# A change to a kernel

A Trainium2 kernel in Tile for eight cores. Each change is traced through the code before it is run; then its result is given, and at the end why.

## The inputs

From the reference program:

~~~python
kernel_name = 'mk_conv_preact_d1_conv_nchw256_20b66c'
_drawn_inputs = setup_float32
def setup_float32(seed: int = 0):
    np.random.seed(seed)
    _w = jnp.asarray
    def _rec_inputs():
        import jax
        import jax.numpy as jnp
        _gk = jax.random.key(0)
        x = -2.928e-05 + 0.1 * jax.random.normal(jax.random.fold_in(_gk, 1), (4, 256, 64, 64), jnp.float32)
        return x
    x = _rec_inputs()
    def _L0_conv_setup():
        import jax, jax.numpy as jnp
        import numpy as np
        B, C, H, W = (4, 256, 64, 64)
        CI = C // 2
        EPS = 1e-05
        key = jax.random.key(0)
        ks = jax.random.split(key, 3)
        return {'x': jax.random.normal(ks[0], (B, C, H, W), dtype=jnp.float32) * 0.1, 'g_w': jax.random.normal(ks[1], (CI, C), dtype=jnp.float32) * 0.05, 'g_b': jnp.zeros((CI,), dtype=jnp.float32), 'W_w': jax.random.normal(ks[2], (C, CI), dtype=jnp.float32) * 0.05, 'W_b': jnp.zeros((C,), dtype=jnp.float32), 'gamma': jnp.ones((C,), dtype=jnp.float32), 'beta': jnp.zeros((C,), dtype=jnp.float32)}
    _L0_conv_all = _L0_conv_setup()
    _L0_conv_in = {k: v for k, v in _L0_conv_all.items() if k in ('g_w', 'g_b', 'W_w', 'W_b', 'gamma', 'beta', )}
    del _L0_conv_all
    return {
        "x": x,
        "L0_conv_g_w": _L0_conv_in["g_w"],
        "L0_conv_g_b": _L0_conv_in["g_b"],
        "L0_conv_W_w": _L0_conv_in["W_w"],
        "L0_conv_W_b": _L0_conv_in["W_b"],
        "L0_conv_gamma": _L0_conv_in["gamma"],
        "L0_conv_beta": _L0_conv_in["beta"],
    }
def setup_float32(seed=0):
    import zlib
    import numpy as np
    out = dict(_drawn_inputs(seed))
    spreads = {'L0_conv_g_b': (0.0, 0.1),
     'L0_conv_W_b': (0.0, 0.1),
     'L0_conv_gamma': (1.0, 0.2),
     'L0_conv_beta': (0.0, 0.1)}
    factors = {}
    for name, (base, spread) in spreads.items():
        noise = np.random.default_rng([zlib.crc32(name.encode()), seed]).standard_normal(out[name].shape)
        drawn = base * np.exp(spread * noise) if base else spread * noise
        out[name] = jnp.asarray(drawn.astype(out[name].dtype))
    for name, factor in factors.items():
        out[name] = (out[name] * factor).astype(out[name].dtype)
    return out
def setup_inputs():
    return {k: jnp.asarray(v).astype(jnp.bfloat16) for k, v in setup_float32(0).items()}
~~~

## The kernel

This version passes the check below.

~~~python
import numpy as np
import concourse.bass as bass
from concourse import mybir
from concourse.libnrt import get_dma_mask_from_physical, logical_to_physical_core_id, PhysicalAddress
F32 = mybir.dt.float32
BF = mybir.dt.bfloat16
AF = mybir.ActivationFunctionType
ALU = mybir.AluOpType
AX = mybir.AxisListType
PS = bass.MemoryType.PSUM
POOL = mybir.EngineType.Pool
NP = 4096
NTOT = 4 * NP
S_SH, T_SH, N_MID = 46.0, -34.0, 256.0
N_LO, N_HI = 156.0, 386.0
HALF = 0.5 + 2.0 ** -8
CROSS = {0: (4, 6), 1: (5, 7), 2: (4, 6), 3: (5, 7)}
def input_shard_spec():
    return {}
def kernel(tc, ins, outs):
    nc = tc.nc
    x, out = ins["x"], outs[0]
    xv = x.rearrange("b (h p) y w -> p b h (y w)", p=128)
    ov = out.rearrange("b (h p) y w -> p b h (y w)", p=128)
    with tc.tile_pool(name="keep", bufs=1) as kp, tc.tile_pool(name="wk", bufs=2) as wk, \
            tc.tile_pool(name="sm", bufs=4) as sm, \
            tc.tile_pool(name="pf", bufs=2, space=PS) as pf, \
            tc.tile_pool(name="pa", bufs=4, space=PS) as pa:
        def ftile():
            return pf.tile([128, 1024], F32, name="f", tag="f")
        def atile():
            return pa.tile([128, 512], F32, name="acc", tag="acc")
        pid = nc.partition_id()
        batch = pid // 2
        half = pid % 2
        nhalf = (pid + 1) % 2
        xs = kp.tile([128, 2, NP], BF, name="xs")
        chunks = [(0, 512), (512, 512), (1024, 512), (1536, 256), (1792, 256)]
        for c0, w in chunks:
            nc.sync.dma_start(out=xs[:, :, c0:c0 + w], in_=xv[:, bass.ds(batch, 1), :, bass.ds(half * 2048 + c0, w)])
        gwr = kp.tile([128, 256], BF, name="gwr")
        nc.sync.dma_start(out=gwr[:], in_=ins["L0_conv_g_w"][:, :])
        wwr = kp.tile([128, 2, 128], BF, name="wwr")
        nc.sync.dma_start(out=wwr[:], in_=ins["L0_conv_W_w"].rearrange("(h p) c -> p h c", p=128))
        gb2 = kp.tile([128, 2, 2], BF, name="gb2")
        nc.sync.dma_start(out=gb2[:, 0, :], in_=ins["L0_conv_gamma"].rearrange("(h p) -> p h", p=128))
        nc.sync.dma_start(out=gb2[:, 1, :], in_=ins["L0_conv_beta"].rearrange("(h p) -> p h", p=128))
        xr = kp.tile([128, 2, 2, NP], BF, name="xr")
        cs = kp.tile([128, 2, 128], F32, name="cs")
        nc.gpsimd.memset(cs[:, 0], 0.0625)
        nc.gpsimd.memset(cs[:, 1], 1.0)
        cgv = cs[:, 0].rearrange("p (j i) -> p j i", i=8)
        nc.gpsimd.affine_select(cgv, cgv, pattern=[[-8, 16], [0, 8]], compare_op=ALU.is_ge, fill=0.0, base=0, channel_multiplier=1)
        nc.gpsimd.affine_select(cgv, cgv, pattern=[[8, 16], [0, 8]], compare_op=ALU.is_ge, fill=0.0, base=7, channel_multiplier=-1)
        cg = kp.tile([128, 128], BF, name="cg")
        nc.gpsimd.tensor_scalar(cg[:], cs[:, 0], 2.0, None, op0=ALU.mult)
        nc.gpsimd.affine_select(cs[:, 1], cs[:, 1], pattern=[[-1, 128]], compare_op=ALU.is_equal, fill=0.0, base=0, channel_multiplier=1)
        idb = kp.tile([128, 128], BF, name="idb")
        nc.gpsimd.tensor_copy(idb[:], cs[:, 1])
        mhalf = kp.tile([128, 128], BF, name="mhalf")
        nc.gpsimd.memset(mhalf[:], -HALF)
        eps = kp.tile([128, 1], F32, name="eps")
        nc.vector.memset(eps[:], 1e-5)
        oneb = kp.tile([128, 1], BF, name="oneb")
        nc.vector.memset(oneb[:], 1.0)
        mh = kp.tile([128, 8], F32, name="mh")
        nc.vector.memset(mh[:], -0.5)
        wbias = kp.tile([128, 1], F32, name="wbias")
        nc.vector.memset(wbias[:], T_SH - N_MID / 2)
        st = kp.tile([128, 5, 6], F32, name="st")
        sa = kp.tile([128, 6], F32, name="sa")
        nc.vector.memset(sa[:, 5:6], 1e-5)
        p1s = atile()
        warm = ftile()
        def keep_warm(n):
            for _ in range(n):
                nc.tensor.matmul(warm[:, 0:512], cg[:], xs[:, 1, 0:512], start=True, stop=True)
        mv = kp.tile([128, 2, 3], F32, name="mv")
        bm = kp.tile([128, 2], F32, name="bm")
        gwT = kp.tile([128, 2, 128], BF, name="gwT")
        WT = kp.tile([128, 2, 128], BF, name="WT")
        mvall = kp.tile([128, 8, 6], F32, name="mvall")
        nc.gpsimd.memset(mvall[:], 0.0)
        with tc.manual_schedule(engines={mybir.EngineType.PE}):
            for i, (c0, w) in enumerate(chunks):
                nc.vector.bn_stats(st[:, i, :], xs[:, 0, c0:c0 + w])
                junk = wk.tile([128, 512], BF, name="junk", tag="T", bufs=9)
                nc.scalar.activation(junk[:, :w], xs[:, 1, c0:c0 + w], AF.Square, scale=2048.0 ** -0.5, accum_out=sa[:, i:i + 1])
                for c in range(c0, c0 + w, 256):
                    nc.tensor.matmul(p1s[:, 0:256], cg[:], xs[:, 1, c:c + 256], start=(c == 0), stop=(c == 1792))
            junk = wk.tile([128, 512], BF, name="junk", tag="T", bufs=9)
            nc.scalar.activation(junk[:, 0:256], p1s[:, 0:256], AF.Identity, scale=1.0 / 2048, accum_out=mv[:, 1, 0:1])
            nc.vector.bn_aggr(bm[:], st[:].rearrange("p k s -> p (k s)"))
            nc.vector.tensor_reduce(mv[:, 1, 2:3], sa[:], axis=AX.X, op=ALU.add)
            nc.vector.tensor_copy(mv[:, 0, 0:1], bm[:, 0:1])
            nc.vector.tensor_scalar(bm[:, 1:2], bm[:, 1:2], 1e-5, None, op0=ALU.add)
            nc.vector.tensor_scalar(mv[:, :, 1], mv[:, :, 0], -1.0, None, op0=ALU.mult)
            mv_ins = nc.vector.scalar_tensor_tensor(mv[:, 0, 2:3], bm[:, 0:1], bm[:, 0:1], bm[:, 1:2], op0=ALU.mult, op1=ALU.add)
            with tc.issue_after(mv_ins.ins):
                nc.vector.memset(xs[:, 0, 2048::512], 0.0)
            for h in range(2):
                pt = atile()
                ptb = pt[:].bitcast(BF)
                nc.tensor.transpose(ptb[:, :128], gwr[:, h * 128:(h + 1) * 128], idb[:])
                nc.tensor.transpose(ptb[:, 128:256], wwr[:, h, :], idb[:])
                nc.scalar.copy(gwT[:, h, :], ptb[:, :128])
                nc.scalar.copy(WT[:, h, :], ptb[:, 128:256])
            keep_warm(6)
            with tc.collective(replica_groups=[list(range(8))], shared_outs=[mvall[:]], sems=1) as cc:
                cc.remote_dma_broadcast_einops(mvall[:], mv[:].rearrange("p h s -> p (h s)"), remote_sem=cc.sems[0], repeat="R p f -> S p R f")
                cc.wait_inc(cc.sems[0], 16, acquire=[mvall[:]], expected_ns=2000)
            pg = atile()
            for t in range(2):
                nc.tensor.matmul(pg[:, 0:6], cs[:, 0], mvall[:, bass.ds(batch * 2 + t, 1), :].rearrange("p b s -> p (b s)"), start=(t == 0), stop=(t == 1))
            keep_warm(6)
        ab = kp.tile([128, 2, 2], F32, name="ab")
        va = kp.tile([128, 2], F32, name="va")
        nms = kp.tile([128, 2, 2], F32, name="nms")
        nm = nms[:, :, 0]
        pgo = pg[:, 0:6].rearrange("p (h s) -> p h s", h=2)
        nc.vector.tensor_copy(nms[:], pgo[:, :, 1:3])
        for h in range(2):
            nc.vector.scalar_tensor_tensor(va[:, h:h + 1], pgo[:, h, 0:1], nm[:, h:h + 1], nms[:, h, 1:2], op0=ALU.mult, op1=ALU.add)
        nc.gpsimd.tensor_tensor(ab[:, 0, :], va[:], mh[:, 0:2], ALU.pow)
        ab_ins = nc.vector.tensor_tensor(ab[:, 1, :], nm, ab[:, 0, :], ALU.mult)
        for k, (c_even, c_odd) in enumerate(((2048, 512), (2560, 0), (3072, 1536), (3584, 1024))):
            tc.keep_in_program_order(nc.sync.dma_start(
                out=xs[:, :, 2048 + k * 512:2560 + k * 512],
                in_=xv[:, bass.ds(batch, 1), :, bass.ds(nhalf * (c_even - c_odd) + c_odd, 512)]))
        for h in range(2):
            tc.keep_in_program_order(nc.sync.dma_start(out=xr[:, 0, h, :], in_=xv[:, 1, h, :]))
        loads = [(1, h, 0) for h in range(2)]
        for h in range(2):
            tc.keep_in_program_order(nc.sync.dma_start(out=xr[:, 1, h, 2048:4096], in_=xv[:, 2, h, 2048:4096]))
        UP = kp.tile([128, 16384], BF, name="UP")
        u = UP[:, 0:8192].rearrange("p (h n) -> p h n", h=2)
        phr = UP[:, 8192:12288].bitcast(F32)
        nn = kp.tile([128, 16], F32, name="nn")
        wcol = kp.tile([128, 16], F32, name="wcol")
        gk = kp.tile([128, 32, 132], BF, name="gk")
        gkf = gk[:].rearrange("p k c -> p (k c)").bitcast(F32).rearrange("p (k c) -> p k c", c=66)
        rbv = gkf[:, :, 65]
        nc.gpsimd.memset(gk[:, 0:16, 129:130], 0.0)
        def prelude(g):
            u2 = xr[:, 1, :, :]
            if g == 0:
                for k in range(2):
                    sl = slice(k * 512, (k + 1) * 512)
                    for h in range(2):
                        nc.vector.tensor_scalar(u[:, h, sl], xs[:, h, sl], nm[:, h:h + 1], ab[:, 0, h:h + 1], op0=ALU.add, op1=ALU.mult)
                    for h in range(2):
                        if h == 0 and k == 1:
                            nc.vector.tensor_tensor(u2[:, h, sl], u[:, h, sl], u[:, h, sl], ALU.mult)
                        else:
                            nc.scalar.activation(u2[:, h, sl], xs[:, h, sl], AF.Square, scale=ab[:, 0, h:h + 1], bias=ab[:, 1, h:h + 1])
                return
            sl = slice(g * 1024, (g + 1) * 1024)
            for h in range(2):
                nc.gpsimd.tensor_scalar(u[:, h, sl], xs[:, h, sl], nm[:, h:h + 1], ab[:, 0, h:h + 1], op0=ALU.add, op1=ALU.mult)
            if g == 1:
                for h in range(2):
                    nc.gpsimd.tensor_tensor(u2[:, h, sl], u[:, h, sl], u[:, h, sl], ALU.mult)
                nc.gpsimd.tensor_tensor(u2[:, 0, sl], u2[:, 0, sl], u2[:, 1, sl], ALU.add)
        def halves(g):
            return (0, 1) if g == 0 else (0,)
        def norms(g, ks=(0, 8)):
            u2 = xr[:, 1, :, g * 1024:(g + 1) * 1024]
            pn = atile()
            for k in range(*ks):
                for h in halves(g):
                    nc.tensor.matmul(pn[:, k:k + 1], u2[:, h, k * 128:(k + 1) * 128], oneb[:], start=(h == 0), stop=(h == halves(g)[-1]))
            ts = slice(g * 8 + ks[0], g * 8 + ks[1])
            nc.vector.tensor_scalar(rbv[:, ts], pn[:, ks[0]:ks[1]], -HALF, S_SH, op0=ALU.mult, op1=ALU.add)
            nc.vector.tensor_scalar(nn[:, ts], pn[:, ks[0]:ks[1]], N_HI, None, op0=ALU.min)
            nc.scalar.activation(wcol[:, ts], nn[:, ts], AF.Exp, bias=wbias[:], scale=HALF)
            nc.vector.tensor_copy(gk[:, ts, 128:129], wcol[:, ts].unsqueeze(2))
        def shifts(g, ks=(0, 1)):
            u2 = xr[:, 1, :, g * 1024:(g + 1) * 1024]
            for k in ks:
                f = atile()
                for h in halves(g):
                    nc.tensor.matmul(f[:], mhalf[:], u2[:, h, k * 512:(k + 1) * 512], start=(h == 0), stop=(h == halves(g)[-1]))
                (nc.vector.tensor_copy if (g, k) == (0, 0) else nc.scalar.copy)(phr[:, g * 1024 + k * 512:g * 1024 + (k + 1) * 512], f[:])
        def values(g):
            for k4 in range(2):
                f = atile()
                t4 = g * 8 + k4 * 4
                for k in range(4):
                    for h in range(2):
                        nc.tensor.matmul(f[:, k * 128:(k + 1) * 128], u[:, h, (t4 + k) * 128:(t4 + k + 1) * 128], gwT[:, h, :], start=(h == 0), stop=(h == 1))
                nc.vector.tensor_tensor(gk[:, t4:t4 + 4, 0:128], f[:].rearrange("p (k c) -> p k c", k=4),
                                        wcol[:, t4:t4 + 4].unsqueeze(2).broadcast_to([128, 4, 128]), ALU.mult)
        for g in range(2):
            prelude(g)
        psend = kp.tile([128, 16, 129], F32, name="psend")
        precv = kp.tile([128, 16, 129], F32, name="precv")
        yT = kp.tile([128, 4, 512], BF, name="yT")
        ws = kp.tile([128, 62], F32, name="ws")
        wsr = ws[:, 0:60].rearrange("p (h k s) -> p h k s", h=2, s=6)
        wsall = kp.tile([128, 8, 62], F32, name="wsall")
        T = {}
        def qkdiag(j, keys, low, early=False):
            e = wk.tile([128, 10, 128], BF, name="e", tag="e3" if j == 3 else "e", bufs=1 if j == 3 else 8)
            t = wk.tile([128, 10, 128], BF, name="T", bufs=9)
            base = (0, 4, 7, 9)
            for tt in range(2):
                f = ftile()
                fs = wk.tile([128, 2, 512], F32, name="fs", tag="fs")
                for i in range(2):
                    k0 = j * 512 + (tt * 2 + i) * 128
                    for h in range(2):
                        nc.tensor.matmul(f[:, i * 512 + (tt * 2 + i) * 128:(i + 1) * 512], u[:, h, k0:k0 + 128], u[:, h, k0:(j + 1) * 512],
                                         start=(h == 0), stop=(h == 1))
                if early and tt == 0:
                    yield
                for i in range(2):
                    r = tt * 2 + i
                    k0, c0 = j * 512 + r * 128, r * 128
                    fr = f[:, i * 512 + c0:(i + 1) * 512]
                    nc.vector.tensor_tensor(fs[:, i, c0:], fr, phr[:, k0:(j + 1) * 512], ALU.add)
                    nc.scalar.activation(e[:, base[r]:base[r] + 4 - r, :].rearrange("p c n -> p (c n)"), fs[:, i, c0:], AF.Exp, bias=rbv[:, j * 4 + r:j * 4 + r + 1])
                    keys.append((j * 4 + r, lambda q, r=r: e[:, base[r] + q - r, :], tuple(range(r, 4))))
                if tt == 1:
                    nc.sync.dma_start_transpose(out=t[:, 0:9], in_=e[:, 0:9].rearrange("p c n -> p (c n)"))
                yield
            for c in range(1, 4):
                low.append((j * 4 + c, lambda q, c=c: t[:, base[q] + c - q, :], tuple(range(c))))
        def qkb(j, b, keys):
            cj = slice(j * 512, (j + 1) * 512)
            e = wk.tile([128, 4, 512], BF, name="e", bufs=8)
            for tt in range(2):
                f = ftile()
                for i in range(2):
                    k0 = b * 512 + (tt * 2 + i) * 128
                    for h in range(2):
                        nc.tensor.matmul(f[:, i * 512:(i + 1) * 512], u[:, h, k0:k0 + 128], u[:, h, cj], start=(h == 0), stop=(h == 1))
                fs = wk.tile([128, 2, 512], F32, name="fs", tag="fs")
                nc.vector.tensor_tensor(fs[:], f[:].rearrange("p (i n) -> p i n", i=2),
                                        phr[:, cj].unsqueeze(1).broadcast_to([128, 2, 512]), ALU.add)
                for i in range(2):
                    kt = b * 4 + tt * 2 + i
                    nc.scalar.activation(e[:, tt * 2 + i, :], fs[:, i, :], AF.Exp, bias=rbv[:, kt:kt + 1])
                if tt == 0:
                    yield
            t = wk.tile([128, 4, 4, 128], BF, name="T", bufs=9)
            nc.sync.dma_start_transpose(out=t[:].rearrange("p q c r -> p (q c) r"), in_=e[:].rearrange("p t n -> p (t n)"))
            T[(j, b)] = t
            keys += [(b * 4 + t_, lambda q, e=e, t_=t_: e[:, t_, q * 128:(q + 1) * 128], (0, 1, 2, 3)) for t_ in range(4)]
            if (j, b) in ((0, 2), (0, 3)):
                lb, lh, lk = loads.pop(0)
                lsl = slice(lk * 2048, (lk + 1) * 2048)
                tc.keep_in_program_order(nc.sync.dma_start(out=xr[:, lb, lh, lsl], in_=xv[:, lb + 1, lh, lsl]))
            yield
        def mix(gen, *work):
            mm = [w for ws_ in work for w in ws_]
            for n in (len(mm) // 2, len(mm)):
                next(gen)
                while mm and n > 0:
                    mm.pop(0)()
                    n -= 1
            for w in mm:
                w()
            for _ in gen:
                pass
        def tkeys(j, only=None):
            keys = []
            for (a, b), t in T.items():
                if b == j and only in (None, a):
                    keys += [(a * 4 + c, lambda q, t=t, c=c: t[:, q, c, :], (0, 1, 2, 3)) for c in range(4)]
            return keys
        def av(keys, acc, first, last, qs=(0, 1, 2, 3)):
            mm = [(kt, q, lhs) for kt, lhs, kq in keys for q in kq if q in qs]
            calls = []
            for n, (kt, q, lhs) in enumerate(mm):
                start = first and all(m[1] // 2 != q // 2 for m in mm[:n])
                stop = last and all(m[1] // 2 != q // 2 for m in mm[n + 1:])
                calls.append(lambda kt=kt, q=q, lhs=lhs, start=start, stop=stop: nc.tensor.matmul(
                    acc[q // 2][:, (q % 2) * 256:(q % 2) * 256 + 129], lhs(q), gk[:, kt, :129], start=start, stop=stop))
            return calls
        def run(calls):
            for c in calls:
                c()
        def aview(a):
            return a[:].rearrange("p (q c) -> p q c", q=2)[:, :, 0:129]
        stat_no = [0]
        def divide(j, n=4, q0=0, eng=None):
            z = precv[:, j * 4 + q0:j * 4 + q0 + n, :]
            rd = sm.tile([128, 4, 1], F32, name="rd")
            tc.keep_in_program_order(nc.vector.reciprocal(rd[:, :n], z[:, :, 128:129]))
            y = wk.tile([128, 4, 128], BF, name="y", bufs=3)
            if eng is nc.vector:
                nc.vector.tensor_tensor(y[:, :n], z[:, :, 0:128], rd[:, :n].broadcast_to([128, n, 128]), ALU.mult)
            else:
                for q in range(n):
                    nc.scalar.activation(y[:, q, :], z[:, q, 0:128], AF.Copy, scale=rd[:, q, :])
            return y
        def project(j, y, n=4, q0=0, eng=None):
            f = atile()
            fb = f[:].bitcast(BF)
            for q in range(n):
                nc.tensor.transpose(fb[:, q * 128:(q + 1) * 128], y[:, q, :], idb[:])
            yt = yT[:, j, q0 * 128:(q0 + n) * 128]
            (nc.vector.tensor_copy if eng is nc.vector else nc.scalar.copy)(yt, fb[:, 0:n * 128])
        def stats(j, n=4, q0=0):
            yt = yT[:, j, q0 * 128:(q0 + n) * 128]
            f = ftile()
            for h in range(2):
                nc.tensor.matmul(f[:, h * 512:h * 512 + n * 128], WT[:, h, :], yt, start=True, stop=True)
            for h in range(2):
                nc.vector.bn_stats(wsr[:, h, stat_no[0], :], f[:, h * 512:h * 512 + n * 128])
            stat_no[0] += 1
        yall = UP[:].rearrange("p (s r n) -> p s r n", s=4, r=8)
        def arms():
            for arm in tc.SwitchCoreId([POOL], n=128):
                log = arm.logical
                base = log - log % 8
                def to(r):
                    me = logical_to_physical_core_id(log, 0)
                    ph = logical_to_physical_core_id(base + r, 0)
                    pa_ = PhysicalAddress.from_phys(ph)
                    mask = 0xFFFF if ph == me else get_dma_mask_from_physical(me, ph)
                    return dict(pid=pa_.pnc, routing_id=pa_.rid, dma_engine_mask=mask)
                n0 = 0
                for r in range(8):
                    a_, b_ = logical_to_physical_core_id(base + r, 0), logical_to_physical_core_id(base, 0)
                    n0 += 16 if a_ == b_ else bin(get_dma_mask_from_physical(a_, b_)).count("1")
                yield log % 8, to, n0
        PEO = mybir.EngineType.PE
        yp = UP[:, 12288:15384].bitcast(F32).rearrange("p (q c) -> p q c", c=129)
        def new():
            return [atile(), atile()]
        def send(j, acc):
            for i in range(2):
                last = nc.vector.tensor_copy(psend[:, (j - 4) * 4 + 2 * i:(j - 4) * 4 + 2 * i + 2, :], aview(acc[i]))
            return last
        def keep(j, acc):
            for i in range(2):
                nc.scalar.copy(yp[:, j * 4 + 2 * i:j * 4 + 2 * i + 2, :], aview(acc[i]))
        def add(j, acc):
            for i in range(2):
                q = slice(j * 4 + 2 * i, j * 4 + 2 * i + 2)
                nc.vector.tensor_tensor(yp[:, q, :], aview(acc[i]), yp[:, q, :], ALU.add)
        def merge(j):
            q = slice(j * 4, j * 4 + 4)
            nc.vector.tensor_tensor(precv[:, q, :], precv[:, q, :], yp[:, q, :], ALU.add)
        K = {(j, b): [] for j in range(4) for b in list(range(j, 4)) + list(CROSS[j])}
        L = {j: [] for j in range(4)}
        def blk(j, b):
            return qkdiag(j, K[j, j], L[j]) if b == j else qkb(j, b, K[j, b])
        def exchange(c0):
            with tc.collective(replica_groups=[list(range(8))], shared_outs=[precv[:, c0 * 4:c0 * 4 + 8]], sems=1, alternate_barrier_sems=True) as cc:
                (r_ex,) = cc.sems
                for rank, to, n0 in arms():
                    for i in range(2):
                        d, q = (c0 + (i ^ (rank % 2))) * 4, (c0 + i) * 4
                        cc.remote_dma(precv[:, d:d + 4, :], psend[:, q:q + 4, :], remote_sem=r_ex, **to(rank ^ 1))
                    cc.wait_inc(r_ex, 32, acquire=[precv[:, c0 * 4:c0 * 4 + 8]], expected_ns=3500)
        with tc.manual_schedule(engines={PEO}):
            g00 = qkdiag(0, K[0, 0], L[0], early=True)
            next(g00)
            shifts(0, (0,))
            norms(0, (0, 4))
            next(g00)
            norms(0, (4, 8))
            shifts(0, (1,))
            for _ in g00:
                pass
            g01 = blk(0, 1)
            next(g01)
            values(0)
            next(g01)
            acc0 = new()
            mix(blk(1, 1))
            gbf = kp.tile([128, 2, 2], F32, name="gbf")
            tc.keep_in_program_order(nc.gpsimd.tensor_copy(gbf[:], gb2[:]))
            norms(1)
            shifts(1)
            mix(blk(0, 2), av(K[0, 0], acc0, True, False))
            values(1)
            nc.vector.tensor_reduce(ws[:, 60:61], rbv[:, 0:16], axis=AX.X, op=ALU.min)
            nc.vector.tensor_reduce(ws[:, 61:62], rbv[:, 0:16], axis=AX.X, op=ALU.max)
            mix(blk(0, 3), av(K[0, 1], acc0, False, False), av(L[0], acc0, False, False))
            for g in (2, 3):
                prelude(g)
            with tc.collective(replica_groups=[list(range(8))], shared_outs=[gk[:, 16:32]], sems=1, alternate_barrier_sems=True) as cc:
                (r_g,) = cc.sems
                for rank, to, n0 in arms():
                    for i in range(4):
                        d = 16 + 4 * (i ^ (1 - rank % 2))
                        cc.remote_dma(gkf[:, d:d + 4, :], gkf[:, 4 * i:4 * i + 4, :], remote_sem=r_g, **to(rank ^ 1))
                    cc.wait_inc(r_g, 64, acquire=[gk[:, 16:32]], expected_ns=3500)
            mix(blk(1, 2), av(K[0, 2], acc0, False, False))
            mix(blk(1, 3), av(K[0, 3], acc0, False, True))
            keep(0, acc0)
            pga = atile()
            for t in range(2):
                nc.tensor.matmul(pga[:, 0:24].rearrange("p (b s) -> p b s", s=6), cs[:, 0], mvall[:].rearrange("p (b t) s -> p b t s", t=2)[:, :, t, :],
                                 start=(t == 0), stop=(t == 1))
            gst = kp.tile([128, 4, 2, 3], F32, name="gst")
            aball = kp.tile([128, 4, 4], F32, name="aball")
            A1 = kp.tile([128, 4, 2], F32, name="A1")
            nc.scalar.copy(gst[:].rearrange("p b h s -> p (b h s)"), pga[:, 0:24])
            nc.vector.tensor_tensor(A1[:], gst[:, :, :, 0], gst[:, :, :, 1], ALU.mult)
            nc.vector.tensor_tensor(A1[:], A1[:], gst[:, :, :, 2], ALU.add)
            nc.gpsimd.tensor_tensor(aball[:, :, 0:2], A1[:], mh[:].rearrange("p (b h) -> p b h", h=2), ALU.pow)
            nc.vector.tensor_tensor(aball[:, :, 2:4], gst[:, :, :, 1], aball[:, :, 0:2], ALU.mult)
            nc.gpsimd.tensor_scalar(A1[:], aball[:, :, 0:2], 1.0, None, op0=ALU.add)
            tiles = [(b, gg, h) for b in range(4) for gg in range(4) for h in range(2)]
            xr3 = []
            def res(b, gg, h):
                sl = slice(gg * 1024, (gg + 1) * 1024)
                if b == 3:
                    return xr3[2 * h + gg // 2][:, gg % 2 * 1024:gg % 2 * 1024 + 1024]
                return xs[:, h, sl] if b == 0 else xr[:, b - 1, h, sl]
            def residual(b, ts=slice(0, 8)):
                for b_, gg, h in tiles[b * 8:b * 8 + 8][ts]:
                    r = res(b, gg, h)
                    tc.keep_in_program_order(nc.gpsimd.tensor_scalar(r, r, A1[:, b, h:h + 1], aball[:, b, 2 + h:3 + h], op0=ALU.mult, op1=ALU.add))
            acc1 = new()
            mix(blk(2, 2), av(K[1, 1], acc1, True, False), av(tkeys(1, 0), acc1, False, False))
            mix(blk(2, 3), av(K[1, 2], acc1, False, False), av(L[1], acc1, False, False))
            residual(0)
            mix(blk(3, 3), av(K[1, 3], acc1, False, True))
            keep(1, acc1)
            acc2 = new()
            mix(blk(0, 4), av(K[2, 2], acc2, True, False), av(L[2], acc2, False, False))
            mix(blk(2, 4), av(K[2, 3], acc2, False, False), av(tkeys(2, 0), acc2, False, False))
            residual(1)
            mix(blk(1, 5), av(tkeys(2, 1), acc2, False, True))
            keep(2, acc2)
            acc4 = new()
            mix(blk(3, 5), av(tkeys(4, 0), acc4, True, False))
            residual(2)
            mix(blk(0, 6), av(tkeys(4, 2), acc4, False, True))
            send(4, acc4)
            acc5 = new()
            mix(blk(2, 6), av(tkeys(5, 1), acc5, True, False))
            mix(blk(1, 7), av(tkeys(5, 3), acc5, False, True))
            send(5, acc5)
        exchange(0)
        with tc.manual_schedule(engines={PEO}):
            accb = new()
            mix(blk(3, 7), av(K[0, 4], accb, True, False), av(K[0, 6], accb, False, True))
            add(0, accb)
            acc6 = new()
            run(av(tkeys(6, 0), acc6, True, False))
            run(av(tkeys(6, 2), acc6, False, True))
            send(6, acc6)
            for i in range(4):
                t_ = wk.tile([128, 2048], BF, name="xr3", tag="e" if i > 1 else "fs", bufs=8 if i > 1 else 2)
                if i < 2:
                    tc.keep_in_program_order(nc.sync.dma_start(out=t_[:], in_=xv[:, 3, i // 2, i % 2 * 2048:i % 2 * 2048 + 2048]))
                xr3.append(t_)
        tc.keep_in_program_order(nc.gpsimd.memset(wsall[:], 0.0))
        with tc.manual_schedule(engines={PEO}):
            sdum = sm.tile([128, 1], F32, name="sdum")
            nc.scalar.activation(sdum[:], K[3, 7][3][1](3)[:, 0:1], AF.Sqrt)
            acc1 = new()
            run(av(K[1, 5], acc1, True, False))
            run(av(K[1, 7], acc1, False, True))
            add(1, acc1)
            nc.gpsimd.tensor_scalar(precv[:, 0:8, 128:129], precv[:, 0:8, 128:129], 1e-37, None, op0=ALU.max)
            merge(0)
            y0 = divide(0)
            merge(1)
            y1 = divide(1)
            accb = new()
            run(av(K[2, 4], accb, True, False))
            run(av(K[2, 6], accb, False, True))
            add(2, accb)
            acc7 = new()
            run(av(tkeys(7, 1), acc7, True, False))
            acc3 = new()
            own3 = [K[3, 3], tkeys(3, 0), tkeys(3, 1), tkeys(3, 2), L[3], K[3, 5], K[3, 7]]
            c01 = [c for i, k in enumerate(own3) for c in av(k, acc3, i == 0, i == 6, qs=(0, 1))]
            c23 = [c for i, k in enumerate(own3) for c in av(k, acc3, i == 0, i == 6, qs=(2, 3))]
            run(c01[:24])
            run(av(tkeys(7, 3), acc7, False, True))
            send(7, acc7)
            project(0, y0)
            run(c01[24:36])
            stats(0)
        exchange(2)
        tc.keep_in_program_order(nc.gpsimd.tensor_scalar(precv[:, 8:16, 128:129], precv[:, 8:16, 128:129], 1e-37, None, op0=ALU.max))
        for i in (2, 3):
            tc.keep_in_program_order(nc.gpsimd.memset(xr3[i][:, 0:1], 0.0))
            tc.keep_in_program_order(nc.sync.dma_start(out=xr3[i][:], in_=xv[:, 3, i // 2, i % 2 * 2048:i % 2 * 2048 + 2048]))
        with tc.manual_schedule(engines={PEO, mybir.EngineType.DVE, mybir.EngineType.Activation}):
            def total(q0, part):
                q = slice(q0, q0 + 2)
                nc.vector.tensor_tensor(precv[:, q, :], part, precv[:, q, :], ALU.add)
            project(1, y1)
            run(c01[36:])
            stats(1)
            merge(2)
            y2 = divide(2)
            run(c23[:24])
            total(12, aview(acc3[0]))
            y3a = divide(3, 2, 0)
            project(2, y2, eng=nc.scalar)
            run(c23[24:36])
            stats(2)
            project(3, y3a, 2, 0, nc.vector)
            run(c23[36:])
            total(14, aview(acc3[1]))
            y3b = divide(3, 2, 2, nc.vector)
            stats(3, 2, 0)
            project(3, y3b, 2, 2, nc.scalar)
            stats(3, 2, 2)
            warm = ftile()
            keep_warm(8)
        with tc.collective(replica_groups=[list(range(8))], shared_outs=[UP[:], wsall[:]], sems=2, alternate_barrier_sems=True) as cc:
            r_y, r_m = cc.sems
            for slots in ((0, 1), (2,)):
                for rank, to, n0 in arms():
                    for s in slots:
                        cc.remote_dma(yall[:, s, rank, :], yT[:, s, :], remote_sem=r_y, **to(0))
            for rank, to, n0 in arms():
                cc.remote_dma(yall[:, 3, rank, :], yT[:, 3, :], remote_sem=r_y, **to(0))
                cc.remote_dma(wsall[:, rank, :], ws[:], remote_sem=r_m, **to(0))
                if rank == 0:
                    cc.wait_inc(r_m, n0, acquire=[wsall[:]], expected_ns=1500)
                    cc.wait_inc(r_y, 4 * n0, acquire=[UP[:]], expected_ns=1800)
        SRC = {0: (0, 0), 1: (0, 1), 2: (1, 0), 3: (1, 1)}
        KIND = "HDHCBCBABCBPCBABCPBCABCPBCBABCAB"
        with tc.If(pid == 0):
            mw = kp.tile([128, 2, 2], F32, name="mw")
            for h in range(2):
                nc.vector.bn_aggr(mw[:, h, :], wsall[:, :, h * 30:(h + 1) * 30])
            sd = kp.tile([128, 2], F32, name="sd")
            sc = kp.tile([128, 2], F32, name="sc")
            dg = kp.tile([128, 2, 128], BF, name="dg")
            tb = kp.tile([128, 2], F32, name="tb")
            Ws = kp.tile([128, 2, 128], BF, name="Ws")
            def coefficients():
                nc.scalar.activation(sd[:], mw[:, :, 1], AF.Sqrt, bias=eps[:])
                nc.vector.reciprocal(sc[:], sd[:])
                nc.vector.tensor_tensor(sc[:], sc[:], gbf[:, 0, :], ALU.mult)
                nc.vector.tensor_tensor(tb[:], sc[:], mw[:, :, 0], ALU.mult)
                t_ins = nc.vector.tensor_tensor(tb[:], gbf[:, 1, :], tb[:], ALU.subtract)
                with tc.issue_after(t_ins.ins):
                    for h in range(2):
                        nc.vector.tensor_scalar(dg[:, h, :], cs[:, 1], sc[:, h:h + 1], None, op0=ALU.mult)
                p1 = atile()
                for h in range(2):
                    nc.tensor.matmul(p1[:, h * 128:(h + 1) * 128], wwr[:, h, :], dg[:, h, :], start=True, stop=True)
                nc.scalar.copy(Ws[:], p1[:, 0:256].rearrange("p (h c) -> p h c", h=2))
            first = []
            for b, gg, h in tiles[:3]:
                f = ftile() if len(first) < 2 else None
                fk = [f[:, 0:512], f[:, 512:1024]] if f is not None else [atile()[:], atile()[:]]
                for k in range(2):
                    nc.tensor.matmul(fk[k], WT[:, h, :], yall[:, SRC[gg][1] * 2 + k, 2 * b + SRC[gg][0], :], start=True, stop=True)
                first.append(fk)
            coefficients()
            ok = kp.tile([128, 3], F32, name="ok")
            okb = kp.tile([128, 1], BF, name="okb")
            oki = kp.tile([1, 1], mybir.dt.int32, name="oki")
            stores = []
            def flag():
                tc.keep_in_program_order(nc.vector.tensor_reduce(ok[:, 0:1], wsall[:, :, 60], axis=AX.X, op=ALU.min))
                tc.keep_in_program_order(nc.vector.tensor_reduce(ok[:, 1:2], wsall[:, :, 61], axis=AX.X, op=ALU.max))
                nc.vector.tensor_scalar(ok[:, 0:1], ok[:, 0:1], S_SH - HALF * N_HI, None, op0=ALU.is_ge)
                nc.vector.tensor_scalar(ok[:, 1:2], ok[:, 1:2], S_SH - HALF * N_LO, None, op0=ALU.is_le)
                nc.vector.tensor_tensor(okb[:], ok[:, 0:1], ok[:, 1:2], ALU.mult)
                pk = atile()
                nc.tensor.matmul(pk[0:1, 0:1], okb[:], oneb[:], start=True, stop=True)
                nc.vector.tensor_copy(oki[:], pk[0:1, 0:1])
            for n, (b, gg, h) in enumerate(tiles):
                rr, part = SRC[gg]
                sl = slice(gg * 1024, (gg + 1) * 1024)
                r = res(b, gg, h)
                if 2 <= n < 10:
                    residual(3, slice(n - 2, n - 1))
                if n == 8:
                    flag()
                o = wk.tile([128, 1024], BF, name="o", tag="T", bufs=9)
                kind = KIND[n]
                if kind in "HD":
                    fk = first[n]
                    for k in range(2):
                        k5 = slice(k * 512, (k + 1) * 512)
                        if kind == "H":
                            nc.scalar.activation(o[:, k5], fk[k], AF.Identity, bias=tb[:, h:h + 1], scale=sc[:, h:h + 1])
                        else:
                            nc.vector.tensor_scalar(o[:, k5], fk[k], sc[:, h:h + 1], tb[:, h:h + 1], op0=ALU.mult, op1=ALU.add)
                        (nc.vector if kind == "H" else nc.gpsimd).tensor_tensor(o[:, k5], o[:, k5], r[:, k5], ALU.add)
                        nc.sync.dma_start(out=ov[:, b, h, gg * 1024 + k * 512:gg * 1024 + (k + 1) * 512], in_=o[:, k5])
                    continue
                if kind == "B":
                    for k in range(2):
                        k5 = slice(k * 512, (k + 1) * 512)
                        f = atile()
                        nc.tensor.matmul(f[:], Ws[:, h, :], yall[:, part * 2 + k, 2 * b + rr, :], start=True, stop=True)
                        nc.vector.scalar_tensor_tensor(o[:, k5], f[:], tb[:, h:h + 1], r[:, k5], op0=ALU.add, op1=ALU.add)
                else:
                    f = ftile()
                    for k in range(2):
                        k5 = slice(k * 512, (k + 1) * 512)
                        if kind == "C":
                            nc.tensor.matmul(f[:, k5], idb[:], r[:, k5], start=True, stop=False)
                        nc.tensor.matmul(f[:, k5], (Ws if kind == "C" else WT)[:, h, :],
                                         yall[:, part * 2 + k, 2 * b + rr, :], start=(kind != "C"), stop=True)
                    nc.scalar.activation(o[:], f[:], AF.Identity, bias=tb[:, h:h + 1], scale=1.0 if kind == "C" else sc[:, h:h + 1])
                    if kind != "C":
                        (nc.vector if kind == "A" else nc.gpsimd).tensor_tensor(o[:], o[:], r, ALU.add)
                stores.append((n + (3 if kind == "P" else 0), ov[:, b, h, sl], o))
                for st_ in sorted(stores, key=lambda t: t[0]):
                    if st_[0] <= n or n == 31:
                        nc.sync.dma_start(out=st_[1], in_=st_[2][:])
                        stores.remove(st_)
            n_ok = nc.values_load(oki[0:1, 0:1], min_val=0, max_val=128)
            with tc.If(n_ok < 128):
                xf, uf = xs, xr[:, 0]
                yf = UP[:].rearrange("p (b n) -> p b n", b=4)
                nc.vector.memset(gk[:, :, 128:129], 1.0)
                for b in range(4):
                    nc.sync.dma_start(out=xf[:], in_=xv[:, b])
                    for h in range(2):
                        nc.vector.tensor_scalar(uf[:, h, :], xf[:, h, :], aball[:, b, h:h + 1], aball[:, b, 2 + h:3 + h], op0=ALU.mult, op1=ALU.add)
                    for t in range(32):
                        f = atile()
                        for h in range(2):
                            nc.tensor.matmul(f[:, 0:128], uf[:, h, t * 128:(t + 1) * 128], gwT[:, h, :], start=(h == 0), stop=(h == 1))
                        nc.vector.tensor_copy(gk[:, t, 0:128], f[:, 0:128])
                    with tc.For_i(0, 32, 1) as i:
                        uq = [uf[:, h, bass.ds(i * 128, 128)] for h in range(2)]
                        mx = sm.tile([128, 9], F32, name="mx", bufs=2)
                        for c in range(8):
                            f = ftile()
                            for h in range(2):
                                nc.tensor.matmul(f[:, 0:512], uq[h], uf[:, h, c * 512:(c + 1) * 512], start=(h == 0), stop=(h == 1))
                            nc.vector.tensor_reduce(mx[:, c:c + 1], f[:, 0:512], axis=AX.X, op=ALU.max)
                        nc.vector.tensor_reduce(mx[:, 8:9], mx[:, 0:8], axis=AX.X, op=ALU.max)
                        nc.vector.tensor_scalar(mx[:, 8:9], mx[:, 8:9], -1.0, None, op0=ALU.mult)
                        ya = atile()
                        for c in range(8):
                            f = ftile()
                            for h in range(2):
                                nc.tensor.matmul(f[:, 0:512], uq[h], uf[:, h, c * 512:(c + 1) * 512], start=(h == 0), stop=(h == 1))
                            e = wk.tile([128, 4, 512], BF, name="ef", tag="T", bufs=9)
                            nc.scalar.activation(e[:, 0, :], f[:, 0:512], AF.Exp, bias=mx[:, 8:9])
                            pt = atile()
                            for t in range(4):
                                nc.tensor.transpose(pt[:].bitcast(BF)[:, t * 128:(t + 1) * 128], e[:, 0, t * 128:(t + 1) * 128], idb[:])
                            nc.vector.tensor_copy(e[:, 1, :], pt[:].bitcast(BF)[:, 0:512])
                            for t in range(4):
                                nc.tensor.matmul(ya[:, 0:129], e[:, 1, t * 128:(t + 1) * 128], gk[:, c * 4 + t, 0:129], start=(c + t == 0), stop=(c == 7 and t == 3))
                        rd = sm.tile([128, 4, 1], F32, name="rd")
                        nc.vector.reciprocal(rd[:, 0], ya[:, 128:129])
                        y = wk.tile([128, 4, 128], BF, name="y", bufs=3)
                        nc.vector.tensor_scalar(y[:, 0], ya[:, 0:128], rd[:, 0], None, op0=ALU.mult)
                        pt = atile()
                        nc.tensor.transpose(pt[:].bitcast(BF)[:, 0:128], y[:, 0], idb[:])
                        nc.vector.tensor_copy(yf[:, b, bass.ds(i * 128, 128)], pt[:].bitcast(BF)[:, 0:128])
                sf = wk.tile([128, 2, 32, 6], F32, name="sf", bufs=1)
                for c in range(32):
                    f = ftile()
                    for h in range(2):
                        nc.tensor.matmul(f[:, h * 512:(h + 1) * 512], WT[:, h, :], yf[:, c // 8, (c % 8) * 512:(c % 8 + 1) * 512], start=True, stop=True)
                        nc.vector.bn_stats(sf[:, h, c, :], f[:, h * 512:(h + 1) * 512])
                for h in range(2):
                    nc.vector.bn_aggr(mw[:, h, :], sf[:, h].rearrange("p c s -> p (c s)"))
                coefficients()
                for b in range(4):
                    nc.sync.dma_start(out=xf[:], in_=xv[:, b])
                    for gg in range(4):
                        for h in range(2):
                            sl = slice(gg * 1024, (gg + 1) * 1024)
                            nc.vector.tensor_scalar(xf[:, h, sl], xf[:, h, sl], A1[:, b, h:h + 1], aball[:, b, 2 + h:3 + h], op0=ALU.mult, op1=ALU.add)
                            o = wk.tile([128, 1024], BF, name="o", tag="T", bufs=9)
                            for k in range(2):
                                k5 = slice(gg * 1024 + k * 512, gg * 1024 + (k + 1) * 512)
                                f = atile()
                                nc.tensor.matmul(f[:], Ws[:, h, :], yf[:, b, k5], start=True, stop=True)
                                nc.vector.scalar_tensor_tensor(o[:, k * 512:(k + 1) * 512], f[:], tb[:, h:h + 1], xf[:, h, k5], op0=ALU.add, op1=ALU.add)
                            nc.sync.dma_start(out=ov[:, b, h, sl], in_=o[:])
~~~

## The check

Each version is built for the chip and then run in the instruction-level simulator with its race detector on. The run must end, and the outputs must be finite and agree with the reference within bounds. A version can fail by a data race, a semaphore race, a deadlock, NaN or inf, wrong values, a read of memory that it has not written, or a refusal by the build. The simulator fills memory that was never written with NaN and refuses most reads of bytes that still belong to an earlier tile. Tile gives a tile its slot at its first write; tiles of one tag take their slots in the order in which the code first writes them, while other ready work may be reordered; a deadlock over slots is found when the kernel is built.

## Change 1, to the kernel above

~~~diff
--- before.py
+++ after.py
@@ -326,7 +326,7 @@
                     n0 += 16 if a_ == b_ else bin(get_dma_mask_from_physical(a_, b_)).count("1")
                 yield log % 8, to, n0
         PEO = mybir.EngineType.PE
-        yp = UP[:, 12288:15384].bitcast(F32).rearrange("p (q c) -> p q c", c=129)
+        yp = kp.tile([128, 12, 129], F32, name="yp")
         def new():
             return [atile(), atile()]
         def send(j, acc):
@@ -405,7 +405,7 @@
             nc.gpsimd.tensor_tensor(aball[:, :, 0:2], A1[:], mh[:].rearrange("p (b h) -> p b h", h=2), ALU.pow)
             nc.vector.tensor_tensor(aball[:, :, 2:4], gst[:, :, :, 1], aball[:, :, 0:2], ALU.mult)
             nc.gpsimd.tensor_scalar(A1[:], aball[:, :, 0:2], 1.0, None, op0=ALU.add)
-            tiles = [(b, gg, h) for b in range(4) for gg in range(4) for h in range(2)]
+            tiles = [(b, gg, h) for g0 in range(2) for b in range(4) for gg in (g0, g0 + 2) for h in range(2)]
             xr3 = []
             def res(b, gg, h):
                 sl = slice(gg * 1024, (gg + 1) * 1024)
@@ -413,7 +413,7 @@
                     return xr3[2 * h + gg // 2][:, gg % 2 * 1024:gg % 2 * 1024 + 1024]
                 return xs[:, h, sl] if b == 0 else xr[:, b - 1, h, sl]
             def residual(b, ts=slice(0, 8)):
-                for b_, gg, h in tiles[b * 8:b * 8 + 8][ts]:
+                for _, gg, h in [t for t in tiles if t[0] == b][ts]:
                     r = res(b, gg, h)
                     tc.keep_in_program_order(nc.gpsimd.tensor_scalar(r, r, A1[:, b, h:h + 1], aball[:, b, 2 + h:3 + h], op0=ALU.mult, op1=ALU.add))
             acc1 = new()
@@ -480,7 +480,15 @@
             project(0, y0)
             run(c01[24:36])
             stats(0)
+            project(1, y1)
         exchange(2)
+        with tc.collective(replica_groups=[list(range(8))], shared_outs=[UP[:, 0:8192]], sems=1, alternate_barrier_sems=True) as cc:
+            (r_y,) = cc.sems
+            for rank, to, n0 in arms():
+                for j in range(2):
+                    cc.remote_dma(yall[:, j, rank, :], yT[:, j, :], remote_sem=r_y, **to(0))
+                if rank == 0:
+                    cc.wait_inc(r_y, 2 * n0, acquire=[UP[:, 0:8192]], expected_ns=3000)
         tc.keep_in_program_order(nc.gpsimd.tensor_scalar(precv[:, 8:16, 128:129], precv[:, 8:16, 128:129], 1e-37, None, op0=ALU.max))
         for i in (2, 3):
             tc.keep_in_program_order(nc.gpsimd.memset(xr3[i][:, 0:1], 0.0))
@@ -489,38 +497,34 @@
             def total(q0, part):
                 q = slice(q0, q0 + 2)
                 nc.vector.tensor_tensor(precv[:, q, :], part, precv[:, q, :], ALU.add)
-            project(1, y1)
             run(c01[36:])
+            merge(2)
+            total(12, aview(acc3[0]))
+            y2 = divide(2)
+            y3a = divide(3, 2, 0)
             stats(1)
-            merge(2)
-            y2 = divide(2)
-            run(c23[:24])
-            total(12, aview(acc3[0]))
-            y3a = divide(3, 2, 0)
+            run(c23[:36])
             project(2, y2, eng=nc.scalar)
-            run(c23[24:36])
-            stats(2)
+            run(c23[36:])
             project(3, y3a, 2, 0, nc.vector)
-            run(c23[36:])
             total(14, aview(acc3[1]))
             y3b = divide(3, 2, 2, nc.vector)
+            stats(2)
             stats(3, 2, 0)
             project(3, y3b, 2, 2, nc.scalar)
             stats(3, 2, 2)
             warm = ftile()
             keep_warm(8)
-        with tc.collective(replica_groups=[list(range(8))], shared_outs=[UP[:], wsall[:]], sems=2, alternate_barrier_sems=True) as cc:
+        with tc.collective(replica_groups=[list(range(8))], shared_outs=[UP[:, 8192:16384], wsall[:]], sems=2, alternate_barrier_sems=True) as cc:
             r_y, r_m = cc.sems
-            for slots in ((0, 1), (2,)):
-                for rank, to, n0 in arms():
-                    for s in slots:
-                        cc.remote_dma(yall[:, s, rank, :], yT[:, s, :], remote_sem=r_y, **to(0))
             for rank, to, n0 in arms():
+                cc.remote_dma(yall[:, 2, rank, :], yT[:, 2, :], remote_sem=r_y, **to(0))
+            for rank, to, n0 in arms():
+                cc.remote_dma(wsall[:, rank, :], ws[:], remote_sem=r_m, **to(0))
                 cc.remote_dma(yall[:, 3, rank, :], yT[:, 3, :], remote_sem=r_y, **to(0))
-                cc.remote_dma(wsall[:, rank, :], ws[:], remote_sem=r_m, **to(0))
                 if rank == 0:
                     cc.wait_inc(r_m, n0, acquire=[wsall[:]], expected_ns=1500)
-                    cc.wait_inc(r_y, 4 * n0, acquire=[UP[:]], expected_ns=1800)
+                    cc.wait_inc(r_y, 2 * n0, acquire=[UP[:, 8192:16384]], expected_ns=3000)
         SRC = {0: (0, 0), 1: (0, 1), 2: (1, 0), 3: (1, 1)}
         KIND = "HDHCBCBABCBPCBABCPBCABCPBCBABCAB"
         with tc.If(pid == 0):
~~~

### Trace

1. The diff, in order.
 - `yp` leaves `UP[:, 12288:15384]` for its own keep tile, [128, 12, 129] F32.
 - `tiles` is reordered so gg 0 and 2 come first for every batch; `residual` now filters `tiles` by batch.
 - `project(1, y1)` moves ahead of `exchange(2)`: one `acc` tile, writes `yT[:, 1]`.
 - A new collective sends `yT` slots 0 and 1 to rank 0's `UP[:, 0:8192]`, waiting on `r_y` for `2 * n0`.
 - The last manual block is reordered on PE, DVE and Activation.
 - The final collective carries slots 2 and 3 plus `ws`; its wait becomes `2 * n0`, its outputs `UP[:, 8192:16384]` and `wsall`.

2. Does `yp` still fit? Bytes per partition, tiles rounded up to 32.
 - `xs` 16384, `xr` 32768, `UP` 32768: 81920. `gk` 8448, `psend` and `precv` 16512, `yT` 4096, `wsall` 1984: 112960.
 - `gwr`, `wwr`, `cs`, `cg`, `idb`, `mhalf`, `gwT`, `WT`, `dg`, `Ws`: 4864, giving 117824. The small keep tiles come to about 1504: 119328.
 - Pool wk: T 9 × 4096 = 36864, e 8 × 4096 = 32768, e3 2560, fs 8192, y 3072, sf 1536: 84992, giving 204320. Pool sm: `rd` 128, `sdum` 128, `mx` 128, giving 204704.
 - `yp` is 6192, padded 6208: 210912. The Trainium skill's SBUF page gives about 208 KiB usable, 212992. About 2080 bytes remain; it fits, though narrowly.

3. Is every `yp` byte written before it is read? `keep(0..2)` writes rows 0-3, 4-7 and 8-11 through `nc.scalar.copy`; `add` and `merge` for j 0, 1, 2 follow. j = 3 never uses it: `total` reads `acc3` directly. All 12 rows are covered.

4. Tile order. The list begins (0,0,0), (0,0,1), (0,2,0), (0,2,1), (1,0,0); n = 15 is (3,2,1), n = 16 is (0,1,0), n = 31 is (3,3,1). `SRC` gives part 0 for gg 0 and 2, so n = 0..15 read slots 0 and 1, the rest slots 2 and 3. `first[n]` uses the same list as the loop, so H, D, H at n = 0, 1, 2 match their matmuls. `ov` slices come from gg, and 32 distinct triples cover the output.

5. Is a residual missed or late? The filter returns eight entries per batch. `residual(3, slice(n - 2, n - 1))` for n = 2..9 does entries 0..7; the first batch 3 tile is n = 12, so all eight come earlier. Batches 0 to 2 use whole calls earlier. For n = 2, `xs[:, 0, 2048:3072]` was done by `residual(0)`. Each element is scaled once.

6. New collective counts. `n0` sums the mask bits of all eight ranks towards rank 0, with 16 for itself. Each rank sends j = 0 and 1, so rank 0 gets exactly `2 * n0`. In the final collective slots 2 and 3 again make `2 * n0` on `r_y`, and one `ws` per rank makes `n0` on `r_m`. The former `4 * n0` matched four sends, so the split agrees. Only the full count releases each wait, which fits the DMA page's rule that an intermediate value shows nothing.

7. Can a remote write hit live bytes on rank 0? `UP[:, 0:8192]` is `u`. Its readers are the qk matmuls, the last being `blk(3, 7)`, and `values`; `prelude` wrote it. All are traced before, and the range is named in `shared_outs`, so readiness depends on those accesses. `phr` (8192:12288) lies outside it and is read last in `blk(3, 7)`; the final collective covers it. The old `yp` bytes now have no local user before slot 3 arrives.

8. Is `yT[:, 1]` ready, and can Pool close a cycle? `project(1, y1)` needs `y1`, from `merge(1)` after `exchange(0)` and the first clamp. None needs a Pool instruction after `exchange(2)`. Rank 0's Pool then waits for eight ranks, each of which sends without depending on rank 0's later clamp. The second clamp, the `xr3` memsets and `merge(2)` come after; no arrow runs back.

9. Barrier semaphores. Alternating collectives now run as g, `exchange(0)`, `exchange(2)`, new, final, so neighbours still differ. Ranks 1-7 wait for no data in the new one, but the final one takes the other semaphore. How the builder handles them is not printed.

10. `acc` slots (4). `acc7` and `acc3[0]` are live; `send(7, acc7)` frees two. `project(0)` and `project(1)` then take one each and are freed by copies. `acc3[1]` is first written by `c23`, then come projects 2, 3a and 3b, with `acc3[0]` freed by `total(12, ...)`. A slot exists each time.

11. Last block on ordered engines. `c01` has 3 + 24 + 5 + 16 = 48 calls, `c23` 7 + 24 + 1 + 16 = 48; cuts 24, 36, end cover `c01`, and 36, end cover `c23`.
 - PE: c01 rest, stats 1, c23[:36], y2 transposes, c23 rest, y3a, stats 2, stats 3a, y3b, stats 3b, warm.
 - DVE: merge 2, total 12, reciprocals, bn_stats 1, the y3a copy, total 14, y3b, the remaining bn_stats.
 - Activation: y2, y3a, the copies for y2 and y3b.
 Does stats 3a's `f` tile stall? It needs bn_stats 1 done, which precedes everything DVE takes from later PE work. Stats 3b needs bn_stats 2, whose inputs are already issued. `total(12, ...)` follows all 48 `c01` calls, `total(14, ...)` all `c23`.

12. `y` (3 slots): y3a takes y0's, y3b takes y1's; both were transposed in the earlier block. `rd` has four, and 3b reuses the first. `stat_no` still runs 0..4 and fills all 30 columns per half. `xr3[2]` and `xr3[3]` need two of eight `e` slots; only `K[3, 5]` and `K[3, 7]` remain live.

13. No fault follows from the printed lines. The riskiest access is the early remote write over `u`, closed by `shared_outs=[UP[:, 0:8192]]` after the last `u` read and by the exact `2 * n0` wait with its acquire. Remaining doubt lies in the 2 KiB of SBUF slack and unprinted barrier handling. The forecast is that the check passes.

Verdict before the run: it passes the check (chance of passing: 77 in 100).

### Result

The version passed the check.

## Why change 1 passed

A near version read memory that it had not written, or went out of bounds:

~~~text
concourse.bass_interp.WorkerFailure: Worker process crashed during simulation: 1 (exit code 1), 2 (exit code 1), 3 (exit code 1), 4 (exit code 1), 5 (exit code 1), 6 (exit code 1), 7 (exit code 1), 8 (exit code 1)
Worker 1 raised RuntimeError: Attempt to read data for sbuf tensor yT_262 (id: 41) accessed memory that's uninitialized
(The other workers' errors are in this exception's `raised`, and on stderr.)
~~~

From that version to this one:

~~~diff
--- before.py
+++ after.py
@@ -481,4 +481,5 @@
             run(c01[24:36])
             stats(0)
+            project(1, y1)
         exchange(2)
         with tc.collective(replica_groups=[list(range(8))], shared_outs=[UP[:, 0:8192]], sems=1, alternate_barrier_sems=True) as cc:
@@ -497,5 +498,4 @@
                 q = slice(q0, q0 + 2)
                 nc.vector.tensor_tensor(precv[:, q, :], part, precv[:, q, :], ALU.add)
-            project(1, y1)
             run(c01[36:])
             merge(2)
~~~

The easiest place to break is the new early collective. It sends `yT[:, j, :]` for `j in range(2)`, so slots 0 and 1 must both be written earlier in program order.

The kernel orders accesses by the order in which the code issues them: a read traced before the write cannot wait for that write. `project(0, y0)` fills slot 0. `project(1, y1)`, now in the block before `exchange(2)`, fills slot 1 through its copy into `yT[:, j, ...]`, so the send waits for that copy.

In the near version `project(1, y1)` stood after the collective, at the head of the last manual block. The send of `yT[:, 1, :]` then had no earlier writer. All eight workers crashed, and worker 1, whose error is the one printed, raised "Attempt to read data for sbuf tensor yT_262 (id: 41) accessed memory that's uninitialized". The message names the tensor and not the slice; it is slot 1, since slot 0 already had its writer and the repair moves only `project(1, y1)`, which writes slot 1. The rule comes from the code order and the message.

On the receiving side, `cc.wait_inc(r_y, 2 * n0, acquire=[UP[:, 0:8192]], expected_ns=3000)` makes rank 0's later reads of slots 0 and 1 wait for the full count.

On a chip. No chip run of this version is shown, and a pass in the simulator leaves that open.

The trace in hindsight. The forecast was right. Step 8 decided it: it asked whether `yT[:, 1]` is ready and followed `project(1, y1)` back to `merge(1)` and `exchange(0)`.

Step 8 is false in "Rank 0's Pool then waits for eight ranks": by default `cc.wait_inc` executes nothing and holds no engine. Rank 0's later accesses of `UP[:, 0:8192]` wait for `2 * n0`. Its finding of no cycle stands. Step 7's list of the readers of `u` leaves out `prelude`, which also reads `u` where it multiplies `u[:, h, sl]` by itself; those reads stand far before the new collective, so its conclusion holds.

The recount of 210912 bytes, 48 and 48 calls, and 30 statistics columns agrees. The pass settles the doubt over the 2080 bytes of slack, and in the simulator that over the barrier semaphores, where step 9 rested on unprinted builder code.

To carry over. When a send is split off and moved earlier, check for each slice it reads that the writing call also stands before it in program order; a writer left behind gives a read of unwritten memory where the slice had no earlier writer.
